# A change to a kernel

A Trainium2 kernel in Tile for eight cores. Each change is traced through the code before it is run; then its result is given, and at the end why.

## The inputs

From the reference program:

~~~python
kernel_name = 'mk_seq_postln_d1_jaxref_r4_da0119'
~~~

The reference program's inputs, by name, type and shape, before any split over the cores:

~~~text
L0_attn_x: bfloat16 [8, 512, 256]
L0_attn_sf_w: bfloat16 [256, 256]
L0_attn_sf_b: bfloat16 [256]
L0_attn_mask: bfloat16 [256, 256]
L0_attn_wq: bfloat16 [256, 256]
L0_attn_bq: bfloat16 [256]
L0_attn_wk: bfloat16 [256, 256]
L0_attn_bk: bfloat16 [256]
L0_attn_wv: bfloat16 [256, 256]
L0_attn_bv: bfloat16 [256]
L0_attn_wo: bfloat16 [256, 256]
L0_attn_bo: bfloat16 [256]
L0_attn_ff1_w: bfloat16 [1024, 256]
L0_attn_ff1_b: bfloat16 [1024]
L0_attn_ff2_w: bfloat16 [256, 1024]
L0_attn_ff2_b: bfloat16 [256]
L0_attn_g1: bfloat16 [256]
L0_attn_b1: bfloat16 [256]
L0_attn_g2: bfloat16 [256]
L0_attn_b2: bfloat16 [256]
L0_attn_g3: bfloat16 [256]
L0_attn_b3: bfloat16 [256]
L0_ffn_centroids: bfloat16 [8, 256]
L0_ffn_ln_g: bfloat16 [8, 256]
L0_ffn_ln_b: bfloat16 [8, 256]
L0_ffn_w1: bfloat16 [8, 1024, 256]
L0_ffn_b1: bfloat16 [8, 1024]
L0_ffn_w2: bfloat16 [8, 256, 1024]
L0_ffn_b2: bfloat16 [8, 256]
~~~

## The kernel

This version passes the check below.

~~~python
import numpy as np
import concourse.bass as bass
from concourse import mybir
from concourse.libnrt import PhysicalAddress, get_dma_mask_from_physical, logical_to_physical_core_id
F32 = mybir.dt.float32
BF = mybir.dt.bfloat16
F16 = mybir.dt.float16
ALU = mybir.AluOpType
ACTF = mybir.ActivationFunctionType
AX = mybir.AxisListType
ALL = ("core_a", "core_b", "hbm")
GROUPS = [list(range(8))]
CAP = 128
SP = 256
def input_shard_spec():
    return {
        "L0_attn_x": (ALL, None, None),
        "L0_attn_ff1_w": (ALL, None),
        "L0_attn_ff2_w": (None, ALL),
        "L0_ffn_w1": (ALL, None, None),
        "L0_ffn_w2": (ALL, None, None),
        "L0_ffn_ln_g": (ALL, None),
        "L0_ffn_ln_b": (ALL, None),
        "L0_ffn_b1": (ALL, None),
    }
def kernel(tc, ins, outs):
    nc = tc.nc
    I = {k.replace("L0_attn_", "").replace("L0_ffn_", "e_"): v[:] for k, v in ins.items()}
    out = outs[0]
    with (
        tc.sbuf_pool(name="keep", bufs=1) as kp,
        tc.sbuf_pool(name="work", bufs=2) as wk,
        tc.psum_pool(name="ps", bufs=1) as ps,
        tc.manual_schedule(engines={mybir.EngineType.PE, mybir.EngineType.DVE, mybir.EngineType.Activation}),
    ):
        ring = [list(range(8)), 0]
        def set_ring(ids):
            ring[0], ring[1] = ids, 0
        def bank(shape, dt, name):
            b = ring[0][ring[1] % len(ring[0])]
            ring[1] += 1
            return ps.tile(shape, dt, name=name, tag="b%d" % b)
        xb = kp.tile([128, 4, 256], BF, name="xb")
        xsrc = I["x"][0].rearrange("(t p) f -> p t f", p=128)
        def load_nat(name, eng):
            t = kp.tile([128, 2, 256], BF, name="n_" + name)
            eng.dma_start(out=t[:], in_=I[name].rearrange("(o p) i -> p o i", p=128))
            return t
        def load_vecs(tile_, names, eng):
            r0 = 0
            for n in names:
                src = I[n]
                src = src.rearrange("(r f) -> r f", f=128) if len(src.shape) == 1 else src.rearrange("e (r f) -> (e r) f", f=128)
                k = src.shape[0]
                eng.dma_start(out=tile_[r0:r0 + k, :], in_=src)
                r0 += k
        ident = kp.tile([128, 128], BF, name="ident")
        nc.gpsimd.memset(ident[:], 0.0)
        nc.gpsimd.affine_select(out=ident[:], in_=ident[:], pattern=[[-1, 128]], compare_op=ALU.not_equal,
                                fill=1.0, base=0, channel_multiplier=1)
        vr0 = kp.tile([4, 128], BF, name="vr0")
        load_vecs(vr0, ["g1", "b1"], nc.scalar)
        nc.sync.dma_start(out=xb[:, 0:2], in_=xsrc[:, 0:2])
        nc.sync.dma_start(out=xb[:, 2:4], in_=xsrc[:, 2:4])
        tc.keep_in_program_order(nc.scalar.preload_act_table(ACTF.Sqrt))
        sfw_n = load_nat("sf_w", nc.sync)
        msk_n = load_nat("mask", nc.sync)
        rowb = kp.tile([1, 4, 256], BF, name="rowb")
        nc.sync.dma_start(out=rowb[:, 0, :], in_=I["sf_b"].unsqueeze(0))
        wq_n = load_nat("wq", nc.sync)
        wk_n = load_nat("wk", nc.sync)
        wv_n = load_nat("wv", nc.sync)
        eps_t = kp.tile([128, 1], F32, name="eps_t")
        nc.gpsimd.memset(eps_t[:], 1e-5)
        ones1 = kp.tile([1, 128], BF, name="ones1")
        nc.gpsimd.memset(ones1[:], 1.0)
        vrA = kp.tile([8, 128], BF, name="vrA")
        load_vecs(vrA, ["g2", "b2", "bq", "bk"], nc.gpsimd)
        ARR = np.zeros((128, 16), np.float32)
        p = np.arange(128)
        ARR[:, 0] = ((p // 16) % 2 == 0)
        ARR[:, 1] = ((p // 16) % 2 == 1)
        for e in range(8):
            ARR[:, 2 + e] = e * SP + p
        cst_d = nc.inline_tensor(ARR)
        cst = kp.tile([128, 16], F32, name="cst")
        nc.gpsimd.dma_start(out=cst[:], in_=cst_d[:])
        vrB = kp.tile([24, 128], BF, name="vrB")
        load_vecs(vrB, ["e_ln_g", "e_ln_b", "e_b1", "g3", "b3", "ff1_b"], nc.gpsimd)
        w1_n = kp.tile([128, 8, 256], BF, name="w1_n", tag="A")
        nc.sync.dma_start(out=w1_n[:], in_=I["e_w1"][0].rearrange("(c p) d -> p c d", p=128))
        w2_n = kp.tile([128, 2, 1024], BF, name="w2_n", tag="B")
        nc.sync.dma_start(out=w2_n[:], in_=I["e_w2"][0].rearrange("(o p) f -> p o f", p=128))
        ff1_n = kp.tile([128, 256], BF, name="ff1_n")
        nc.sync.dma_start(out=ff1_n[:], in_=I["ff1_w"])
        ff2_n = kp.tile([128, 2, 128], BF, name="ff2_n")
        nc.sync.dma_start(out=ff2_n[:], in_=I["ff2_w"].rearrange("(o p) i -> p o i", p=128))
        nc.sync.dma_start(out=rowb[:, 1, :], in_=I["bv"].unsqueeze(0))
        wo_n = load_nat("wo", nc.sync)
        nc.sync.dma_start(out=rowb[:, 2, :], in_=I["bo"].unsqueeze(0))
        nc.sync.dma_start(out=rowb[:, 3, :], in_=I["ff2_b"].unsqueeze(0))
        cen_n = kp.tile([8, 256], BF, name="cen_n")
        nc.sync.dma_start(out=cen_n[:], in_=I["e_centroids"])
        eb2 = kp.tile([8, 256], BF, name="eb2")
        nc.sync.dma_start(out=eb2[:], in_=I["e_b2"])
        caus = kp.tile([128, 128], BF, name="caus")
        nc.gpsimd.memset(caus[:], 1.0)
        nc.gpsimd.affine_select(out=caus[:], in_=caus[:], pattern=[[1, 128]], compare_op=ALU.is_ge,
                                fill=0.0, base=0, channel_multiplier=-1)
        va = kp.tile([128, 4, 16, 17], BF, name="va")
        nc.gpsimd.memset(va[:, :, :, 16:17], 1.0)
        act_copy, dve_copy = nc.scalar.copy, nc.vector.tensor_copy
        def warm(n):
            if n:
                junk = bank([128, 4, 128], F32, "junk")
                for _ in range(n):
                    nc.tensor.matmul(junk[:], lhsT=ident[:], rhs=ident[:].unsqueeze(1).broadcast_to([128, 4, 128]),
                                     start=True, stop=True)
        def ln_stats(src_of, name):
            mv = wk.tile([128, 2, 2], F32, name="mv_" + name, bufs=2)
            sts = []
            for i in range(2):
                st = wk.tile([128, 6], F32, name="st", bufs=4)
                nc.vector.bn_stats(out=st[:], in_=src_of(i))
                sts.append(st)
            for i in range(2):
                nc.vector.bn_aggr(out=mv[:, i, :], in_=sts[i][:])
            return mv
        def ln_sd(mv, name):
            sd = wk.tile([128, 2], F32, name="sd_" + name, bufs=2)
            nc.scalar.activation(out=sd[:], in_=mv[:, :, 1], func=ACTF.Sqrt, bias=eps_t[:], scale=1.0)
            return sd
        def ln_apply(src_of, mv, sd, name):
            rs = wk.tile([128, 2], F32, name="rs_" + name, bufs=2)
            nc.vector.reciprocal(out=rs[:], in_=sd[:])
            xhs = []
            for i in range(2):
                xh = wk.tile([128, 256], BF, name="xh", bufs=4)
                nc.vector.tensor_scalar(out=xh[:], in0=src_of(i), scalar1=mv[:, i, 0:1], scalar2=rs[:, i:i + 1],
                                        op0=ALU.subtract, op1=ALU.mult)
                xhs.append(xh)
            return xhs
        def pair_T(xhs):
            tr = bank([128, 2, 256], BF, "tr")
            for i in range(2):
                for k in range(2):
                    nc.tensor.transpose(out=tr[:, k, i * 128:(i + 1) * 128], in_=xhs[i][:, k * 128:(k + 1) * 128],
                                        identity=ident[:])
            return tr
        def affine_evac(dst, tr, h, g, b):
            for k in range(2):
                nc.scalar.activation(out=dst[:, k, h * 256:(h + 1) * 256], in_=tr[:, k, :], func=ACTF.Identity,
                                     scale=g(k), bias=b(k))
        def weight_T(nat):
            tr = bank([128, 2, 256], BF, "trw")
            for k in range(2):
                for o in range(2):
                    nc.tensor.transpose(out=tr[:, k, o * 128:(o + 1) * 128], in_=nat[:, o, k * 128:(k + 1) * 128],
                                        identity=ident[:])
            return tr
        def weight_out(tr, name, copy):
            wt = kp.tile([128, 2, 256], BF, name="t_" + name)
            copy(out=wt[:], in_=tr[:])
            return wt
        def vec_T(rows, n):
            tr = bank([128, n], BF, "trv")
            nc.tensor.transpose(out=tr[:], in_=rows[:], identity=ident[0:n, 0:n])
            return tr
        def vec_out(tr, n, name):
            c = kp.tile([128, n], F32, name=name)
            nc.vector.tensor_copy(out=c[:], in_=tr[:])
            return c
        def bias_bank(brow, name):
            acc = bank([128, 2, 256], F32, name)
            nc.tensor.matmul(acc[:], lhsT=ones1[:], rhs=rowb[:, brow:brow + 1, :].broadcast_to([1, 2, 256]),
                             start=True, stop=True)
            return acc
        def add_mm(dst, lhsT, rhs):
            nc.tensor.matmul(dst, lhsT=lhsT, rhs=rhs, start=False, stop=True, skip_group_check=True)
        x1 = kp.tile([128, 4, 256], F32, name="x1", tag="G")
        lnT = kp.tile([128, 2, 512], BF, name="ln1T", tag="lnT_a")
        xp = lambda h: (lambda i: xb[:, 2 * h + i])
        x1p = lambda h: (lambda i: x1[:, 2 * h + i])
        warm(5)
        mv0 = ln_stats(xp(0), "a0")
        mv1 = ln_stats(xp(1), "a1")
        sd0, sd1 = ln_sd(mv0, "a0"), ln_sd(mv1, "a1")
        xh0 = ln_apply(xp(0), mv0, sd0, "a0")
        trv0 = vec_T(vr0, 4)
        tr0 = pair_T(xh0)
        c0 = vec_out(trv0, 4, "c0")
        W_n = kp.tile([128, 2, 256], BF, name="W_n")
        nc.vector.tensor_tensor(out=W_n[:], in0=sfw_n[:], in1=msk_n[:], op=ALU.mult)
        xh1 = ln_apply(xp(1), mv1, sd1, "a1")
        trs = weight_T(W_n)
        sfT = weight_out(trs, "sf", dve_copy)
        tr1 = pair_T(xh1)
        g1c, b1c = (lambda k: c0[:, k:k + 1]), (lambda k: c0[:, 2 + k:3 + k])
        affine_evac(lnT, tr0, 0, g1c, b1c)
        affine_evac(lnT, tr1, 1, g1c, b1c)
        accs1 = [bias_bank(0, "acc") for _ in range(2)]
        s2 = []
        trq = weight_T(wq_n)
        for h in range(2):
            for i in range(2):
                t = 2 * h + i
                for k in range(2):
                    add_mm(accs1[h][:, i, :], lnT[:, k, t * 128:(t + 1) * 128], sfT[:, k, :])
        trk = weight_T(wk_n)
        trv = weight_T(wv_n)
        trA = vec_T(vrA, 8)
        def x1_add(h):
            nc.vector.tensor_tensor(out=x1[:, 2 * h:2 * h + 2], in0=accs1[h][:], in1=xb[:, 2 * h:2 * h + 2], op=ALU.add)
        x1_add(0)
        mv0 = ln_stats(x1p(0), "b0")
        wqT = weight_out(trq, "wq", act_copy)
        sd0 = ln_sd(mv0, "b0")
        x1_add(1)
        xh0 = ln_apply(x1p(0), mv0, sd0, "b0")
        mv1 = ln_stats(x1p(1), "b1")
        cA = vec_out(trA, 8, "cA")
        wkT = weight_out(trk, "wk", act_copy)
        sd1 = ln_sd(mv1, "b1")
        xh1 = ln_apply(x1p(1), mv1, sd1, "b1")
        q4b = kp.tile([128, 2], F32, name="q4b")
        nc.vector.tensor_scalar(out=q4b[:], in0=cA[:, 4:6], scalar1=0.25, scalar2=None, op0=ALU.mult)
        kb1 = kp.tile([128, 2], F32, name="kb1")
        nc.vector.tensor_scalar(out=kb1[:], in0=cA[:, 6:8], scalar1=cst[:, 1:2], scalar2=None, op0=ALU.mult)
        ln2T = kp.tile([128, 2, 512], BF, name="ln2T", tag="lnT_b")
        g2c, b2c = (lambda k: cA[:, k:k + 1]), (lambda k: cA[:, 2 + k:3 + k])
        WL = 4096 + 16
        wp = kp.tile([128, WL], BF, name="wp", tag="D")
        w1t = kp.tile([128, 2, 1024], BF, name="w1t", tag="H")
        def w1_block(k, copy):
            trb = bank([128, 1024], BF, "trb")
            for c in range(8):
                nc.tensor.transpose(out=trb[:, c * 128:(c + 1) * 128], in_=w1_n[:, c, k * 128:(k + 1) * 128],
                                    identity=ident[:])
            copy(out=w1t[:, k, :], in_=trb[:])
        def w2_block(h, copy):
            trb = bank([128, 1024], BF, "trb2")
            for cc in range(4):
                for o in range(2):
                    c = 4 * h + cc
                    nc.tensor.transpose(out=trb[:, cc * 256 + o * 128:cc * 256 + (o + 1) * 128],
                                        in_=w2_n[:, o, c * 128:(c + 1) * 128], identity=ident[:])
            copy(out=wp[:, 2048 + h * 1024:2048 + (h + 1) * 1024], in_=trb[:])
        w1_block(0, act_copy)
        affine_evac(ln2T, pair_T(xh0), 0, g2c, b2c)
        w1_block(1, dve_copy)
        affine_evac(ln2T, pair_T(xh1), 1, g2c, b2c)
        wvT = weight_out(trv, "wv", dve_copy)
        ffp = kp.tile([128, 512], BF, name="ffp")
        def ff_block():
            trf = bank([128, 512], BF, "trf")
            for k in range(2):
                nc.tensor.transpose(out=trf[:, k * 128:(k + 1) * 128], in_=ff1_n[:, k * 128:(k + 1) * 128], identity=ident[:])
            for o in range(2):
                nc.tensor.transpose(out=trf[:, 256 + o * 128:256 + (o + 1) * 128], in_=ff2_n[:, o, :], identity=ident[:])
            nc.vector.tensor_copy(out=ffp[:], in_=trf[:])
        def w_finish():
            cB = vec_out(vec_T(vrB, 24), 24, "cB")
            for k in range(2):
                nc.gpsimd.tensor_scalar(out=wp[:, k * 1024:(k + 1) * 1024], in0=w1t[:, k, :], scalar1=cB[:, k:k + 1],
                                        scalar2=None, op0=ALU.mult)
            lbc = kp.tile([128, 2], BF, name="lbc")
            nc.vector.tensor_copy(out=lbc[:], in_=cB[:, 2:4])
            pb1 = bank([128, 8], F32, "pb1")
            for c in range(8):
                for k in range(2):
                    nc.tensor.matmul(pb1[:, c:c + 1], lhsT=w1t[:, k, c * 128:(c + 1) * 128], rhs=lbc[:, k:k + 1],
                                     start=(k == 0), stop=(k == 1))
            b1f = kp.tile([128, 8], F32, name="b1f")
            nc.vector.tensor_tensor(out=b1f[:], in0=pb1[:], in1=cB[:, 4:12], op=ALU.add)
            nc.vector.tensor_copy(out=wp[:, 4096:4104], in_=b1f[:])
            nc.vector.tensor_tensor(out=wp[:, 4104:4112], in0=b1f[:], in1=wp[:, 4096:4104], op=ALU.subtract)
            ffa = kp.tile([128, 8, 512], BF, name="ffa")
            wa = kp.tile([128, 8, WL], BF, name="wa")
            with tc.collective(replica_groups=GROUPS, shared_outs=[ffa[:], wa[:]], sems=2) as cc:
                m0, m1 = cc.sems
                inc0 = cc.remote_dma_broadcast_einops(ffa[:], ffp[:], remote_sem=m0, repeat="R p f -> S p R f")
                inc1 = cc.remote_dma_broadcast_einops(wa[:], wp[:], remote_sem=m1, repeat="R p f -> S p R f")
                cc.wait_inc(m0, inc0, acquire=[ffa[:]])
                cc.wait_inc(m1, inc1, acquire=[wa[:]])
            return cB, ffa, wa
        qT = kp.tile([128, 2, 512], BF, name="qT", tag="I")
        kTm = kp.tile([128, 2, 2, 512], BF, name="kTm", tag="F")
        def qk(o, which):
            pq = bank([128, 512], F32, "pq")
            for k in range(2):
                nc.tensor.matmul(pq[:], lhsT=(wqT if which == "q" else wkT)[:, k, o * 128:(o + 1) * 128], rhs=ln2T[:, k, :],
                                 start=(k == 0), stop=(k == 1))
            if which == "q":
                nc.scalar.activation(out=qT[:, o, :], in_=pq[:], func=ACTF.Identity, scale=0.25, bias=q4b[:, o:o + 1])
            elif which == "k0":
                nc.vector.tensor_scalar(out=kTm[:, 0, o, :], in0=pq[:], scalar1=cA[:, 6 + o:7 + o], scalar2=cst[:, 0:1],
                                        op0=ALU.add, op1=ALU.mult)
            else:
                nc.scalar.activation(out=kTm[:, 1, o, :], in_=pq[:], func=ACTF.Identity, scale=cst[:, 1:2],
                                     bias=kb1[:, o:o + 1])
        def v_proj(hh):
            pv = bias_bank(1, "pv")
            for i in range(2):
                t = 2 * hh + i
                for k in range(2):
                    add_mm(pv[:, i, :], ln2T[:, k, t * 128:(t + 1) * 128], wvT[:, k, :])
            nc.vector.tensor_copy(out=va[:, 2 * hh:2 * hh + 2, :, 0:16], in_=pv[:].rearrange("p t (h d) -> p t h d", d=16))
        ctxn = kp.tile([128, 4, 256], BF, name="ctxn")
        rounds = {}
        def open_round(r):
            att = kp.tile([128, 5120], BF, name="att", tag="att%d" % (r % 2))
            rounds[r] = (att[:, 0:2048].rearrange("p (h k q) -> p h k q", h=4, k=4),
                         att[:, 2048:4096].rearrange("p (h q) -> p h q", h=4),
                         att[:, 4096:5120].rearrange("p (j q) -> p j q", j=4))
        def score_mm(r, dst, j, kc, q0):
            c, par = r // 2, r % 2
            nc.tensor.matmul(dst, lhsT=kTm[32 * j:32 * j + 32, par, c, kc * 128:(kc + 1) * 128],
                             rhs=qT[32 * j:32 * j + 32, c, q0:q0 + dst.shape[1]], start=True, stop=True)
        def scores_diag(r):
            aD = rounds[r][0]
            dt = [bank([128, 4, 128], F32, "sd") for _ in range(4)]
            for kc in range(4):
                for j in range(4):
                    score_mm(r, dt[j][:, kc, :], j, kc, kc * 128)
            for j in range(4):
                nc.vector.scalar_tensor_tensor(out=aD[:, j], in0=dt[j][:], scalar=0.0,
                                               in1=caus[:].unsqueeze(1).broadcast_to([128, 4, 128]),
                                               op0=ALU.max, op1=ALU.mult)
        def scores_off(r, js):
            aO = rounds[r][1]
            ot = {j: bank([128, 512], F32, "so") for j in js}
            for kc, lo, hi in ((0, 0, 384), (2, 384, 512)):
                for j in js:
                    score_mm(r, ot[j][:, lo:hi], j, kc, (kc + 1) * 128)
            for j in js:
                nc.scalar.activation(out=aO[:, j], in_=ot[j][:], func=ACTF.Relu)
        def scores_kc1(r):
            aP = rounds[r][2]
            for j in range(4):
                pt = bank([128, 256], F32, "sp")
                score_mm(r, pt[:], j, 1, 256)
                nc.scalar.activation(out=aP[:, j], in_=pt[:], func=ACTF.Relu)
        def av(r, qcs, cx):
            aD, aO, aP = rounds[r]
            c, par = r // 2, r % 2
            for j in range(4):
                h = 8 * c + 2 * j + par
                for qi, qc in enumerate(qcs):
                    for kc in range(qc + 1):
                        if kc == qc:
                            lhs = aD[:, j, kc, :]
                        elif kc == 0:
                            lhs = aO[:, j, (qc - 1) * 128:qc * 128]
                        elif kc == 2:
                            lhs = aO[:, j, 384:512]
                        else:
                            lhs = aP[:, j, (qc - 2) * 128:(qc - 1) * 128]
                        nc.tensor.matmul(cx[:, qi, j, :], lhsT=lhs, rhs=va[:, kc, h, :], start=(kc == 0), stop=(kc == qc))
        def norm(r, qcs, cx):
            c, par, n = r // 2, r % 2, len(qcs)
            rec = wk.tile([128, n, 4, 1], F32, name="rec%d" % n, bufs=2)
            nc.vector.tensor_scalar(out=rec[:], in0=cx[:, :, :, 16:17], scalar1=1e-9, scalar2=None, op0=ALU.add)
            nc.vector.reciprocal(out=rec[:], in_=rec[:])
            dst = ctxn[:, qcs[0]:qcs[0] + n, c * 128:(c + 1) * 128].rearrange("p t (j s d) -> p t j s d", s=2, d=16)
            nc.vector.tensor_tensor(out=dst[:, :, :, par, :], in0=cx[:, :, :, 0:16],
                                    in1=rec[:].broadcast_to([128, n, 4, 16]), op=ALU.mult)
        def cx_tile(b, n):
            return ps.tile([128, n, 4, 17], F32, name="cx", tag="b%d" % b)
        ctxT = kp.tile([128, 2, 512], BF, name="ctxT")
        def ctx_T(c, hh):
            tr = bank([128, 2, 128], BF, "trc")
            for i in range(2):
                nc.tensor.transpose(out=tr[:, i, :], in_=ctxn[:, 2 * hh + i, c * 128:(c + 1) * 128], identity=ident[:])
            nc.scalar.copy(out=ctxT[:, c, hh * 256:(hh + 1) * 256].rearrange("p (t q) -> p t q", t=2), in_=tr[:])
        ALLQ = (0, 1, 2, 3)
        qk(0, "q")
        qk(0, "k0")
        qk(0, "k1")
        set_ring([0, 1, 2, 3, 4, 5, 6])
        open_round(0)
        scores_diag(0)
        scores_off(0, (0, 1, 2))
        v_proj(0)
        scores_off(0, (3,))
        scores_kc1(0)
        v_proj(1)
        w2_block(0, act_copy)
        w2_block(1, dve_copy)
        ff_block()
        cB, ffa, wa = w_finish()
        for r in range(1, 4):
            open_round(r)
            scores_diag(r)
            scores_off(r, (0, 1, 2))
            cx = cx_tile(7, 4)
            av(r - 1, ALLQ, cx)
            scores_off(r, (3,))
            scores_kc1(r)
            norm(r - 1, ALLQ, cx)
            if r == 1:
                qk(1, "q")
                qk(1, "k0")
                qk(1, "k1")
            if r == 2:
                woT = weight_out(weight_T(wo_n), "wo", dve_copy)
                ctx_T(0, 0)
                ctx_T(0, 1)
        pacc = []
        for h in range(2):
            acc = bias_bank(2, "acc2")
            for i in range(2):
                t = 2 * h + i
                add_mm(acc[:, i, :], ctxT[:, 0, t * 128:(t + 1) * 128], woT[:, 0, :])
            pacc.append(acc)
        cxa, cxb = bank([128, 2, 4, 17], F32, "cxa"), bank([128, 2, 4, 17], F32, "cxb")
        av(3, (0, 1), cxa)
        norm(3, (0, 1), cxa)
        av(3, (2, 3), cxb)
        ctx_T(1, 0)
        norm(3, (2, 3), cxb)
        def wo_finish(h):
            for i in range(2):
                t = 2 * h + i
                add_mm(pacc[h][:, i, :], ctxT[:, 1, t * 128:(t + 1) * 128], woT[:, 1, :])
        wo_finish(0)
        ctx_T(1, 1)
        wo_finish(1)
        triu = kp.tile([128, 128], BF, name="triu")
        nc.gpsimd.memset(triu[:], 1.0)
        nc.gpsimd.affine_select(out=triu[:], in_=triu[:], pattern=[[1, 128]], compare_op=ALU.is_gt,
                                fill=0.0, base=0, channel_multiplier=-1)
        onesb = kp.tile([128, 128], BF, name="onesb")
        nc.gpsimd.memset(onesb[:], 1.0)
        onesh = kp.tile([128, 128], F16, name="onesh")
        nc.gpsimd.memset(onesh[:], 1.0)
        zrow = kp.tile([1, 512], BF, name="zrow")
        nc.gpsimd.memset(zrow[:], 0.0)
        identf = kp.tile([128, 128], F32, name="identf")
        nc.gpsimd.tensor_copy(out=identf[:], in_=ident[:])
        iotah = kp.tile([128, 8, CAP], F16, name="iotah")
        nc.gpsimd.iota(iotah[:], pattern=[[SP, 8], [1, CAP]], base=0, channel_multiplier=0,
                       allow_small_or_imprecise_dtypes=True)
        ecst = kp.tile([128, 4, 8], F32, name="ecst")
        nc.gpsimd.iota(ecst[:], pattern=[[0, 4], [SP, 8]], base=0, channel_multiplier=0,
                       allow_small_or_imprecise_dtypes=True)
        rev8 = kp.tile([128, 4, 8], F32, name="rev8")
        nc.gpsimd.iota(rev8[:], pattern=[[0, 4], [-1, 8]], base=8, channel_multiplier=0,
                       allow_small_or_imprecise_dtypes=True)
        x0f = kp.tile([128, 4, 256], F32, name="x0f")
        x2 = kp.tile([128, 4, 256], F32, name="x2")
        x2p = lambda h: (lambda i: x2[:, 2 * h + i])
        ln3T = kp.tile([128, 2, 512], BF, name="ln3T", tag="lnT_a")
        def x2_add(h):
            nc.vector.tensor_tensor(out=x2[:, 2 * h:2 * h + 2], in0=pacc[h][:], in1=x1[:, 2 * h:2 * h + 2], op=ALU.add)
            for t in (2 * h, 2 * h + 1):
                nc.gpsimd.tensor_tensor(out=x0f[:, t], in0=xb[:, t], in1=x2[:, t], op=ALU.add)
        x2_add(0)
        mv0 = ln_stats(x2p(0), "c0")
        sd0 = ln_sd(mv0, "c0")
        x2_add(1)
        xh0 = ln_apply(x2p(0), mv0, sd0, "c0")
        mv1 = ln_stats(x2p(1), "c1")
        sd1 = ln_sd(mv1, "c1")
        xh1 = ln_apply(x2p(1), mv1, sd1, "c1")
        g3c, b3c = (lambda k: cB[:, 12 + k:13 + k]), (lambda k: cB[:, 14 + k:15 + k])
        f1b = lambda c: cB[:, 16 + c:17 + c]
        csum = kp.tile([8, 1], F32, name="csum")
        nc.vector.reduce_sum(out=csum[:], in_=cen_n[:], axis=AX.X)
        nc.vector.tensor_scalar(out=csum[:], in0=csum[:], scalar1=1.0 / 256, scalar2=None, op0=ALU.mult)
        cen_f = kp.tile([8, 256], F32, name="cen_f")
        nc.vector.tensor_scalar(out=cen_f[:], in0=cen_n[:], scalar1=csum[:], scalar2=None, op0=ALU.subtract)
        cT = kp.tile([128, 2, 8], F32, name="cT")
        def cen_T():
            trc = bank([128, 2, 8], F32, "trcen")
            for k in range(2):
                nc.tensor.transpose(out=trc[:, k, :], in_=cen_f[:, k * 128:(k + 1) * 128], identity=identf[0:8, 0:8])
            nc.scalar.copy(out=cT[:], in_=trc[:])
        set_ring([0, 1, 2, 3, 4, 5, 6])
        aff = ps.tile([128, 4, 8], F32, name="paff", tag="b7")
        warm(4)
        hT = kp.tile([128, 8, 512], BF, name="hT", tag="E")
        def ff1(h, cps):
            for cp in cps:
                ph = bank([128, 2, 256], F32, "ph")
                for ci in range(2):
                    c = 2 * cp + ci
                    for k in range(2):
                        nc.tensor.matmul(ph[:, ci, :], lhsT=ffa[:, c, k * 128:(k + 1) * 128],
                                         rhs=ln3T[:, k, h * 256:(h + 1) * 256], start=(k == 0), stop=(k == 1))
                for ci in range(2):
                    c = 2 * cp + ci
                    dst = hT[:, c, h * 256:(h + 1) * 256]
                    if cp % 2 == 0:
                        nc.scalar.activation(out=dst, in_=ph[:, ci, :], func=ACTF.Relu, bias=f1b(c))
                    else:
                        nc.vector.tensor_scalar(out=dst, in0=ph[:, ci, :], scalar1=f1b(c),
                                                scalar2=0.0, op0=ALU.add, op1=ALU.max)
        u = kp.tile([128, 4, 256], F32, name="u", tag="C")
        x2x = kp.tile([128, 4, 256], F32, name="x2x", tag="A")
        xg = kp.tile([128, 4, 256], BF, name="xg", tag="I")
        xT = kp.tile([128, 2, 512], F32, name="xT", tag="B")
        up = lambda h: (lambda i: u[:, 2 * h + i])
        def ff2(t):
            acc = bank([128, 256], F32, "acc3")
            nc.tensor.matmul(acc[:], lhsT=ones1[:], rhs=rowb[:, 3, :], start=True, stop=False)
            for c in range(8):
                nc.tensor.matmul(acc[:], lhsT=hT[:, c, t * 128:(t + 1) * 128], rhs=ffa[:, c, 256:512],
                                 start=False, stop=(c == 7))
            nc.vector.tensor_tensor(out=u[:, t], in0=acc[:], in1=x0f[:, t], op=ALU.add)
        def u_T(t):
            tr = bank([128, 2, 128], F32, "trx")
            for k in range(2):
                nc.tensor.transpose(out=tr[:, k, :], in_=u[:, t, k * 128:(k + 1) * 128], identity=identf[:])
            nc.scalar.copy(out=xT[:, :, t * 128:(t + 1) * 128], in_=tr[:])
        def raw_aff(t):
            for k in range(2):
                nc.tensor.matmul(aff[:, t, :], lhsT=xT[:, k, t * 128:(t + 1) * 128], rhs=cT[:, k, :],
                                 start=(k == 0), stop=(k == 1))
        r1 = kp.tile([128, 4], F32, name="r1")
        rr4 = kp.tile([128, 4], F32, name="rr4")
        post = {}
        def post_a(h):
            mv = ln_stats(up(h), "post%d" % h)
            post[h] = mv, ln_sd(mv, "post%d" % h)
        def post_b(h):
            mv, sd = post[h]
            r = r1[:, 2 * h:2 * h + 2]
            nc.vector.reciprocal(out=r, in_=sd[:])
            vv = wk.tile([128, 2], F32, name="vv", bufs=2)
            nc.vector.tensor_tensor(out=vv[:], in0=r, in1=r, op=ALU.mult)
            nc.vector.tensor_tensor(out=vv[:], in0=vv[:], in1=mv[:, :, 1], op=ALU.mult)
            sd2 = wk.tile([128, 2], F32, name="sd2", bufs=2)
            nc.scalar.activation(out=sd2[:], in_=vv[:], func=ACTF.Sqrt, bias=eps_t[:], scale=1.0)
            r2 = wk.tile([128, 2], F32, name="r2", bufs=2)
            nc.vector.tensor_scalar(out=r2[:], in0=r, scalar1=2.0, scalar2=None, op0=ALU.mult)
            for i in range(2):
                t = 2 * h + i
                nc.gpsimd.tensor_scalar(out=x2x[:, t], in0=u[:, t], scalar1=mv[:, i, 0:1], scalar2=r2[:, i:i + 1],
                                        op0=ALU.subtract, op1=ALU.mult)
            post[h] = mv, sd2
        def post_c(h):
            mv, sd2 = post[h]
            rr = rr4[:, 2 * h:2 * h + 2]
            nc.vector.reciprocal(out=rr, in_=sd2[:])
            nc.vector.tensor_tensor(out=rr, in0=rr, in1=r1[:, 2 * h:2 * h + 2], op=ALU.mult)
        def post_d(t):
            mv = post[t // 2][0]
            nc.vector.tensor_scalar(out=xg[:, t], in0=u[:, t], scalar1=mv[:, t % 2, 0:1], scalar2=rr4[:, t:t + 1],
                                    op0=ALU.subtract, op1=ALU.mult)
        affine_evac(ln3T, pair_T(xh0), 0, g3c, b3c)
        ff1(0, (0, 1))
        affine_evac(ln3T, pair_T(xh1), 1, g3c, b3c)
        ff1(0, (2, 3))
        ff1(1, (0, 1))
        cen_T()
        ff1(1, (2, 3))
        ff2(0)
        ff2(1)
        post_a(0)
        ff2(2)
        u_T(0)
        u_T(1)
        post_b(0)
        ff2(3)
        raw_aff(0)
        raw_aff(1)
        post_c(0)
        u_T(2)
        post_d(0)
        raw_aff(2)
        warm(1)
        u_T(3)
        post_a(1)
        post_d(1)
        raw_aff(3)
        post_b(1)
        warm(4)
        amax = kp.tile([128, 4, 1], F32, name="amax")
        nc.vector.reduce_max(out=amax[:], in_=aff[:], axis=AX.X)
        eq = kp.tile([128, 4, 8], F32, name="eq")
        nc.vector.tensor_tensor(out=eq[:], in0=aff[:], in1=amax[:].broadcast_to([128, 4, 8]), op=ALU.is_equal)
        nc.vector.tensor_tensor(out=eq[:], in0=eq[:], in1=rev8[:], op=ALU.mult)
        first = kp.tile([128, 4, 1], F32, name="first")
        nc.vector.reduce_max(out=first[:], in_=eq[:], axis=AX.X)
        oneh = kp.tile([128, 4, 8], BF, name="oneh")
        nc.vector.tensor_tensor(out=oneh[:], in0=rev8[:], in1=first[:].broadcast_to([128, 4, 8]), op=ALU.is_equal)
        pcum = bank([128, 4, 8], F32, "pcum")
        nc.tensor.matmul(pcum[:], lhsT=triu[:], rhs=oneh[:], start=True, stop=False)
        for t in range(3):
            m = 3 - t
            nc.tensor.matmul(pcum[:, t + 1:4, :], lhsT=onesb[:], rhs=oneh[:, t:t + 1, :].broadcast_to([128, m, 8]),
                             start=False, stop=(t == 2))
        warm(4)
        post_c(1)
        post_d(2)
        post_d(3)
        posn = kp.tile([128, 4, 8], F32, name="posn")
        nc.vector.scalar_tensor_tensor(out=posn[:], in0=pcum[:], scalar=float(SP - 1), in1=ecst[:], op0=ALU.min, op1=ALU.add)
        nc.vector.tensor_tensor(out=posn[:], in0=posn[:], in1=oneh[:], op=ALU.mult)
        slot = kp.tile([128, 4, 1], F32, name="slot")
        nc.vector.reduce_sum(out=slot[:], in_=posn[:], axis=AX.X)
        P = kp.tile([128, 4, 8, CAP], BF, name="P", tag="D")
        for h in range(2):
            for t in range(4):
                nc.vector.tensor_scalar(out=P[:, t, 4 * h:4 * h + 4], in0=iotah[:, 4 * h:4 * h + 4], scalar1=slot[:, t, :],
                                        scalar2=None, op0=ALU.is_equal)
        alin = kp.tile([128, 4], F32, name="alin")
        nc.gpsimd.tensor_tensor(out=alin[:], in0=amax[:].rearrange("p t o -> p (t o)"), in1=r1[:], op=ALU.mult)
        alpha = kp.tile([128, 4], F32, name="alpha")
        nc.scalar.activation(out=alpha[:], in_=alin[:], func=ACTF.Sigmoid)
        nc.scalar.preload_act_table(ACTF.Sqrt)
        ohT = kp.tile([8, 512], BF, name="ohT")
        set_ring([0, 1, 2, 3, 4, 5])
        accs = [ps.tile([128, 2, 256], F32, name="facc", tag="b%d" % i) for i in (6, 7)]
        xsT = kp.tile([128, 2, 8, CAP], BF, name="xsT", tag="F")
        def gather(h):
            pg = [bank([128, 4, CAP], F32, "pg") for _ in range(2)]
            for t in range(4):
                for k in range(2):
                    nc.tensor.matmul(pg[k][:], lhsT=xg[:, t, k * 128:(k + 1) * 128], rhs=P[:, t, 4 * h:4 * h + 4],
                                     start=(t == 0), stop=(t == 3))
            for k in range(2):
                (dve_copy if k else act_copy)(out=xsT[:, k, 4 * h:4 * h + 4], in_=pg[k][:])
        gather(0)
        gather(1)
        troh = bank([8, 512], BF, "troh")
        for t in range(4):
            nc.tensor.transpose(out=troh[:, t * 128:(t + 1) * 128], in_=oneh[:, t, :], identity=ident[:])
        nc.scalar.copy(out=ohT[:], in_=troh[:])
        b1a = kp.tile([128, 8, 8], F32, name="b1a")
        nc.vector.tensor_tensor(out=b1a[:], in0=wa[:, :, 4096:4104], in1=wa[:, :, 4104:4112], op=ALU.add)
        PT = kp.tile([128, 8, 512], BF, name="PT", tag="E")
        Y = kp.tile([128, 8, 256], BF, name="Y", tag="G")
        sb = kp.tile([128, 512], F16, name="sb")
        def slot_rows():
            psb = bank([128, 512], F32, "psb")
            for t in range(4):
                dg = wk.tile([128, 128], F16, name="dg", bufs=4)
                nc.vector.tensor_scalar(out=dg[:], in0=ident[:], scalar1=slot[:, t, :], scalar2=None, op0=ALU.mult)
                nc.tensor.matmul(psb[:, t * 128:(t + 1) * 128], lhsT=onesh[:], rhs=dg[:], start=True, stop=True)
            nc.scalar.copy(out=sb[:], in_=psb[:])
        def combine_init():
            for i in range(2):
                nc.tensor.matmul(accs[i][:].rearrange("p t f -> p (t f)"), lhsT=zrow[:, 0:128], rhs=zrow[:], start=True, stop=True)
                for j in range(2):
                    t = 2 * i + j
                    nc.tensor.matmul(accs[i][:, j, :], lhsT=ohT[:, t * 128:(t + 1) * 128], rhs=eb2[:], start=False, stop=True,
                                     skip_group_check=True)
        hts = {}
        def mm1(e):
            ht = wk.tile([128, 8, CAP], BF, name="ht", bufs=3)
            b1 = b1a[:, e]
            for g in range(2):
                ph = bank([128, 4, CAP], F32, "ph1")
                for cc in range(4):
                    c = 4 * g + cc
                    for k in range(2):
                        nc.tensor.matmul(ph[:, cc, :], lhsT=wa[:, e, k * 1024 + c * 128:k * 1024 + (c + 1) * 128],
                                         rhs=xsT[:, k, e, :], start=(k == 0), stop=(k == 1))
                for cc in range(4):
                    c = 4 * g + cc
                    if g == 0:
                        nc.scalar.activation(out=ht[:, c, :], in_=ph[:, cc, :], func=ACTF.Relu, bias=b1[:, c:c + 1])
                    else:
                        nc.vector.tensor_scalar(out=ht[:, c, :], in0=ph[:, cc, :], scalar1=b1[:, c:c + 1], scalar2=0.0,
                                                op0=ALU.add, op1=ALU.max)
            hts[e] = ht
        def mm2(e):
            py = bank([128, 256], F32, "py")
            for c in range(8):
                nc.tensor.matmul(py[:], lhsT=hts[e][:, c, :], rhs=wa[:, e, 2048 + c * 256:2048 + (c + 1) * 256],
                                 start=(c == 0), stop=(c == 7))
            nc.scalar.copy(out=Y[:, e, :], in_=py[:])
            nc.vector.tensor_scalar(out=PT[:, e, :], in0=sb[:], scalar1=cst[:, 2 + e:3 + e], scalar2=None,
                                    op0=ALU.is_equal)
        def comb(e):
            for t in range(4):
                nc.tensor.matmul(accs[t // 2][:, t % 2, :], lhsT=PT[:, e, t * 128:(t + 1) * 128], rhs=Y[:, e, :],
                                 start=False, stop=True, skip_group_check=True)
        mm1(0)
        mm1(1)
        slot_rows()
        combine_init()
        mm2(0)
        for e in range(2, 8):
            mm1(e)
            mm2(e - 1)
            comb(e - 2)
        comb(6)
        mm2(7)
        comb(7)
        ob = kp.tile([128, 4, 256], BF, name="ob", tag="H")
        og = [kp.tile([128, 2, 8, 256], BF, name="og", tag="att%d" % i) for i in range(2)]
        fin = {}
        def fin_a(t):
            z = wk.tile([128, 256], F32, name="z", bufs=3)
            nc.vector.scalar_tensor_tensor(out=z[:], in0=accs[t // 2][:, t % 2, :], scalar=alpha[:, t:t + 1], in1=x2x[:, t],
                                           op0=ALU.mult, op1=ALU.add)
            st = wk.tile([128, 6], F32, name="st", bufs=4)
            nc.vector.bn_stats(out=st[:], in_=z[:])
            mv = wk.tile([128, 2], F32, name="mvf", bufs=4)
            nc.vector.bn_aggr(out=mv[:], in_=st[:])
            sd = wk.tile([128, 1], F32, name="sdf", bufs=4)
            nc.scalar.activation(out=sd[:], in_=mv[:, 1:2], func=ACTF.Sqrt, bias=eps_t[:], scale=1.0)
            fin[t] = z, mv, sd
        def fin_b(t):
            z, mv, sd = fin[t]
            rs = wk.tile([128, 1], F32, name="rsf", bufs=4)
            nc.vector.reciprocal(out=rs[:], in_=sd[:])
            nc.vector.tensor_scalar(out=ob[:, t], in0=z[:], scalar1=mv[:, 0:1], scalar2=rs[:],
                                    op0=ALU.subtract, op1=ALU.mult)
        fin_a(0)
        for t in range(1, 4):
            fin_a(t)
            fin_b(t - 1)
        fin_b(3)
        dst = out.rearrange("r (t p) f -> t p r f", p=128)
        n_eng = None
        with tc.collective(replica_groups=GROUPS, shared_outs=[og[0][:], og[1][:]], sems=4) as cc:
            for arm in tc.SwitchCoreId([mybir.EngineType.Pool, mybir.EngineType.SP], n=256):
                rank = arm.logical % 8
                here = lambda r: logical_to_physical_core_id(arm.logical - rank + r, arm.node_id_4, trn_type="TRN2")
                if rank == 0:
                    cc.wait_entry_barrier(synchronizes=[og[0][:], og[1][:]])
                    for t in range(4):
                        nc.sync.dma_start(out=dst[t][:, 0], in_=ob[:, t])
                        n = sum(get_dma_mask_from_physical(here(r), here(0)).bit_count() for r in range(1, 8))
                        cc.wait_inc(cc.sems[t], n, acquire=[og[t // 2][:, t % 2]])
                        nc.sync.dma_start(out=dst[t][:, 1:8], in_=og[t // 2][:, t % 2, 1:8])
                else:
                    to = PhysicalAddress.from_phys(here(0), node_id=arm.node_id_4)
                    for t in range(4):
                        cc.remote_dma(og[t // 2][:, t % 2, rank], ob[:, t], remote_sem=cc.sems[t], pid=to.pnc,
                                      routing_id=to.rid, dma_engine_mask=get_dma_mask_from_physical(here(rank), here(0)))
~~~

## The check

Each version is built for the chip and then run in the instruction-level simulator with its race detector on. The run must end, and the outputs must be finite and agree with the reference within bounds. A version can fail by a data race, a semaphore race, a deadlock, NaN or inf, wrong values, a read of memory that it has not written, or a refusal by the build. The simulator fills memory that was never written with NaN and refuses most reads of bytes that still belong to an earlier tile. Tile gives a tile its slot at its first write; tiles of one tag take their slots in the order in which the code first writes them, while other ready work may be reordered; a deadlock over slots is found when the kernel is built.

## Change 1, to the kernel above

~~~diff
--- before.py
+++ after.py
@@ -97,7 +97,8 @@
         nc.sync.dma_start(out=ff2_n[:], in_=I["ff2_w"].rearrange("(o p) i -> p o i", p=128))
         nc.sync.dma_start(out=rowb[:, 1, :], in_=I["bv"].unsqueeze(0))
         wo_n = load_nat("wo", nc.sync)
-        nc.sync.dma_start(out=rowb[:, 2, :], in_=I["bo"].unsqueeze(0))
+        bo_bc = kp.tile([128, 256], BF, name="bo_bc")
+        nc.sync.dma_start(out=bo_bc[:], in_=I["bo"].unsqueeze(0).broadcast_to([128, 256]))
         nc.sync.dma_start(out=rowb[:, 3, :], in_=I["ff2_b"].unsqueeze(0))
         cen_n = kp.tile([8, 256], BF, name="cen_n")
         nc.sync.dma_start(out=cen_n[:], in_=I["e_centroids"])
@@ -107,7 +108,8 @@
         nc.gpsimd.memset(caus[:], 1.0)
         nc.gpsimd.affine_select(out=caus[:], in_=caus[:], pattern=[[1, 128]], compare_op=ALU.is_ge,
                                 fill=0.0, base=0, channel_multiplier=-1)
-        va = kp.tile([128, 4, 16, 17], BF, name="va")
+        va = kp.tile([128, 4, 16, 32], BF, name="va")
+        nc.gpsimd.memset(va[:, :, :, 17:32], 0.0)
         nc.gpsimd.memset(va[:, :, :, 16:17], 1.0)
         act_copy, dve_copy = nc.scalar.copy, nc.vector.tensor_copy
         def warm(n):
@@ -140,17 +142,20 @@
                                         op0=ALU.subtract, op1=ALU.mult)
                 xhs.append(xh)
             return xhs
-        def pair_T(xhs):
-            tr = bank([128, 2, 256], BF, "tr")
-            for i in range(2):
+        def pair_T(xhs, dst, h, g, b, dve=True):
+            trs = [bank([128, 256], BF, "tr") for _ in range(2)]
+            for k in range(2):
+                for i in range(2):
+                    nc.tensor.transpose(out=trs[k][:, i * 128:(i + 1) * 128], in_=xhs[i][:, k * 128:(k + 1) * 128],
+                                        identity=ident[:])
+            def evac():
                 for k in range(2):
-                    nc.tensor.transpose(out=tr[:, k, i * 128:(i + 1) * 128], in_=xhs[i][:, k * 128:(k + 1) * 128],
-                                        identity=ident[:])
-            return tr
-        def affine_evac(dst, tr, h, g, b):
-            for k in range(2):
-                nc.scalar.activation(out=dst[:, k, h * 256:(h + 1) * 256], in_=tr[:, k, :], func=ACTF.Identity,
-                                     scale=g(k), bias=b(k))
+                    d = dst[:, k, h * 256:(h + 1) * 256]
+                    if k and dve:
+                        nc.vector.tensor_scalar(out=d, in0=trs[k][:], scalar1=g(k), scalar2=b(k), op0=ALU.mult, op1=ALU.add)
+                    else:
+                        nc.scalar.activation(out=d, in_=trs[k][:], func=ACTF.Identity, scale=g(k), bias=b(k))
+            return evac
         def weight_T(nat):
             tr = bank([128, 2, 256], BF, "trw")
             for k in range(2):
@@ -187,17 +192,17 @@
         sd0, sd1 = ln_sd(mv0, "a0"), ln_sd(mv1, "a1")
         xh0 = ln_apply(xp(0), mv0, sd0, "a0")
         trv0 = vec_T(vr0, 4)
-        tr0 = pair_T(xh0)
+        g1c, b1c = (lambda k: c0[:, k:k + 1]), (lambda k: c0[:, 2 + k:3 + k])
+        ev0 = pair_T(xh0, lnT, 0, g1c, b1c, dve=False)
         c0 = vec_out(trv0, 4, "c0")
         W_n = kp.tile([128, 2, 256], BF, name="W_n")
         nc.vector.tensor_tensor(out=W_n[:], in0=sfw_n[:], in1=msk_n[:], op=ALU.mult)
         xh1 = ln_apply(xp(1), mv1, sd1, "a1")
         trs = weight_T(W_n)
         sfT = weight_out(trs, "sf", dve_copy)
-        tr1 = pair_T(xh1)
-        g1c, b1c = (lambda k: c0[:, k:k + 1]), (lambda k: c0[:, 2 + k:3 + k])
-        affine_evac(lnT, tr0, 0, g1c, b1c)
-        affine_evac(lnT, tr1, 1, g1c, b1c)
+        ev1 = pair_T(xh1, lnT, 1, g1c, b1c)
+        ev0()
+        ev1()
         accs1 = [bias_bank(0, "acc") for _ in range(2)]
         s2 = []
         trq = weight_T(wq_n)
@@ -231,24 +236,33 @@
         WL = 4096 + 16
         wp = kp.tile([128, WL], BF, name="wp", tag="D")
         w1t = kp.tile([128, 2, 1024], BF, name="w1t", tag="H")
-        def w1_block(k, copy):
+        def w1_T(k):
             trb = bank([128, 1024], BF, "trb")
             for c in range(8):
                 nc.tensor.transpose(out=trb[:, c * 128:(c + 1) * 128], in_=w1_n[:, c, k * 128:(k + 1) * 128],
                                     identity=ident[:])
+            return trb
+        def w1_block(k, copy):
+            trb = w1_T(k)
             copy(out=w1t[:, k, :], in_=trb[:])
-        def w2_block(h, copy):
+        def w2_T(h):
             trb = bank([128, 1024], BF, "trb2")
             for cc in range(4):
                 for o in range(2):
                     c = 4 * h + cc
                     nc.tensor.transpose(out=trb[:, cc * 256 + o * 128:cc * 256 + (o + 1) * 128],
                                         in_=w2_n[:, o, c * 128:(c + 1) * 128], identity=ident[:])
+            return trb
+        def w2_block(h, copy):
+            trb = w2_T(h)
             copy(out=wp[:, 2048 + h * 1024:2048 + (h + 1) * 1024], in_=trb[:])
         w1_block(0, act_copy)
-        affine_evac(ln2T, pair_T(xh0), 0, g2c, b2c)
-        w1_block(1, dve_copy)
-        affine_evac(ln2T, pair_T(xh1), 1, g2c, b2c)
+        tb1 = w1_T(1)
+        tb2 = w2_T(0)
+        pair_T(xh0, ln2T, 0, g2c, b2c, dve=False)()
+        pair_T(xh1, ln2T, 1, g2c, b2c)()
+        dve_copy(out=w1t[:, 1, :], in_=tb1[:])
+        dve_copy(out=wp[:, 2048:3072], in_=tb2[:])
         wvT = weight_out(trv, "wv", dve_copy)
         ffp = kp.tile([128, 512], BF, name="ffp")
         def ff_block():
@@ -365,7 +379,7 @@
             nc.vector.tensor_tensor(out=dst[:, :, :, par, :], in0=cx[:, :, :, 0:16],
                                     in1=rec[:].broadcast_to([128, n, 4, 16]), op=ALU.mult)
         def cx_tile(b, n):
-            return ps.tile([128, n, 4, 17], F32, name="cx", tag="b%d" % b)
+            return ps.tile([128, n, 4, 32], F32, name="cx", tag="b%d" % b)
         ctxT = kp.tile([128, 2, 512], BF, name="ctxT")
         def ctx_T(c, hh):
             tr = bank([128, 2, 128], BF, "trc")
@@ -373,6 +387,7 @@
                 nc.tensor.transpose(out=tr[:, i, :], in_=ctxn[:, 2 * hh + i, c * 128:(c + 1) * 128], identity=ident[:])
             nc.scalar.copy(out=ctxT[:, c, hh * 256:(hh + 1) * 256].rearrange("p (t q) -> p t q", t=2), in_=tr[:])
         ALLQ = (0, 1, 2, 3)
+        x1b = kp.tile([128, 4, 256], F32, name="x1b", tag="A")
         qk(0, "q")
         qk(0, "k0")
         qk(0, "k1")
@@ -384,19 +399,12 @@
         scores_off(0, (3,))
         scores_kc1(0)
         v_proj(1)
-        w2_block(0, act_copy)
-        w2_block(1, dve_copy)
-        ff_block()
-        cB, ffa, wa = w_finish()
         for r in range(1, 4):
             open_round(r)
             scores_diag(r)
             scores_off(r, (0, 1, 2))
             cx = cx_tile(7, 4)
             av(r - 1, ALLQ, cx)
-            scores_off(r, (3,))
-            scores_kc1(r)
-            norm(r - 1, ALLQ, cx)
             if r == 1:
                 qk(1, "q")
                 qk(1, "k0")
@@ -405,26 +413,33 @@
                 woT = weight_out(weight_T(wo_n), "wo", dve_copy)
                 ctx_T(0, 0)
                 ctx_T(0, 1)
-        pacc = []
-        for h in range(2):
-            acc = bias_bank(2, "acc2")
-            for i in range(2):
-                t = 2 * h + i
-                add_mm(acc[:, i, :], ctxT[:, 0, t * 128:(t + 1) * 128], woT[:, 0, :])
-            pacc.append(acc)
-        cxa, cxb = bank([128, 2, 4, 17], F32, "cxa"), bank([128, 2, 4, 17], F32, "cxb")
+            scores_off(r, (3,))
+            scores_kc1(r)
+            norm(r - 1, ALLQ, cx)
+            if r == 1:
+                ff_block()
+                w2_block(1, dve_copy)
+                cB, ffa, wa = w_finish()
+            else:
+                warm(1)
+        cxa, cxb = bank([128, 2, 4, 32], F32, "cxa"), bank([128, 2, 4, 32], F32, "cxb")
         av(3, (0, 1), cxa)
         norm(3, (0, 1), cxa)
         av(3, (2, 3), cxb)
         ctx_T(1, 0)
         norm(3, (2, 3), cxb)
-        def wo_finish(h):
-            for i in range(2):
-                t = 2 * h + i
-                add_mm(pacc[h][:, i, :], ctxT[:, 1, t * 128:(t + 1) * 128], woT[:, 1, :])
-        wo_finish(0)
+        pacc = {}
+        def wo_proj(h):
+            for t in (2 * h, 2 * h + 1):
+                pacc[t] = bank([128, 256], F32, "acc2")
+                for c in range(2):
+                    nc.tensor.matmul(pacc[t][:], lhsT=ctxT[:, c, t * 128:(t + 1) * 128], rhs=woT[:, c, :],
+                                     start=(c == 0), stop=(c == 1))
+        wo_proj(0)
         ctx_T(1, 1)
-        wo_finish(1)
+        wo_proj(1)
+        for t in range(4):
+            nc.gpsimd.tensor_tensor(out=x1b[:, t], in0=x1[:, t], in1=bo_bc[:], op=ALU.add)
         triu = kp.tile([128, 128], BF, name="triu")
         nc.gpsimd.memset(triu[:], 1.0)
         nc.gpsimd.affine_select(out=triu[:], in_=triu[:], pattern=[[1, 128]], compare_op=ALU.is_gt,
@@ -451,8 +466,8 @@
         x2p = lambda h: (lambda i: x2[:, 2 * h + i])
         ln3T = kp.tile([128, 2, 512], BF, name="ln3T", tag="lnT_a")
         def x2_add(h):
-            nc.vector.tensor_tensor(out=x2[:, 2 * h:2 * h + 2], in0=pacc[h][:], in1=x1[:, 2 * h:2 * h + 2], op=ALU.add)
             for t in (2 * h, 2 * h + 1):
+                nc.vector.tensor_tensor(out=x2[:, t], in0=pacc[t][:], in1=x1b[:, t], op=ALU.add)
                 nc.gpsimd.tensor_tensor(out=x0f[:, t], in0=xb[:, t], in1=x2[:, t], op=ALU.add)
         x2_add(0)
         mv0 = ln_stats(x2p(0), "c0")
@@ -547,9 +562,9 @@
             mv = post[t // 2][0]
             nc.vector.tensor_scalar(out=xg[:, t], in0=u[:, t], scalar1=mv[:, t % 2, 0:1], scalar2=rr4[:, t:t + 1],
                                     op0=ALU.subtract, op1=ALU.mult)
-        affine_evac(ln3T, pair_T(xh0), 0, g3c, b3c)
+        pair_T(xh0, ln3T, 0, g3c, b3c)()
         ff1(0, (0, 1))
-        affine_evac(ln3T, pair_T(xh1), 1, g3c, b3c)
+        pair_T(xh1, ln3T, 1, g3c, b3c)()
         ff1(0, (2, 3))
         ff1(1, (0, 1))
         cen_T()
~~~

### Trace

1. Hunks in order.
- `rowb[:, 2, :]` load replaced by `bo_bc` [128,256] BF, a broadcast DMA on SP.
- `va` widened from 17 to 32 columns, with a memset of 17:32.
- `pair_T` now takes two banks per call and returns `evac`; the k=1 half goes to DVE unless `dve=False`. `affine_evac` is gone.
- LN1 section uses `ev0`, `ev1`.
- `w1_T`, `w2_T` are split out; `tb1`, `tb2` are held across two `pair_T` calls, and their copies follow.
- `cx_tile` widened to 32 columns.
- `x1b` F32 [128,4,256] on tag "A".
- `w2_block`, `ff_block`, `w_finish` move inside round r=1; `scores_off(r, (3,))`, `scores_kc1`, `norm` move after the projections; `warm(1)` in later rounds.
- `pacc` becomes four single-tile banks; `x1b` adds run on GpSimd; `x2_add` works per tile.
- LN3 calls use the new `pair_T`.

2. `bo_bc`. Its source is `I["bo"].unsqueeze(0).broadcast_to([128, 256])`, a repeated source; the Trainium skill's DMA page lets a source repeat. BF to BF means no cast, so SP may issue it. Row 2 of `rowb` loses its writer; the surviving readers are `bias_bank(0)`, `bias_bank(1)` and `rowb[:, 3, :]`. None reads row 2.

3. `va` and `cx`. Columns 0:16 come from `v_proj`, 16 from the memset of 1.0, and 17:32 from the memset of 0.0, so all 32 columns of `rhs=va[:, kc, h, :]` are written. `cx` is 4·4·32·4 = 2048 bytes, exactly one bank. The output `cx[:, qi, j, :]` has 32 columns, matching. `norm` reads 0:16 and 16:17 only. The shapes agree.

4. `ev0` is built before `c0` exists. The lambdas are called only inside `evac`, and `ev0()` stands after `c0 = vec_out(...)`, so the late binding resolves.

5. Ring, initially `list(range(8))`, counted by call to `bank`. `warm(5)`: index 0, b0. `trv0`: b1. `pair_T(xh0)`: b2, b3. `weight_T(W_n)`: b4. `pair_T(xh1)`: b5, b6. The two `accs1`: b7, b0. `trq`: index 9, b1. `trk`: index 10, b2. `trv`: index 11, b3. `trA`: index 12, b4.

Releases for these reuses: b0 junk has no reader; b1 `trv0` is read by `c0` on DVE; b2 and b3 are read by `ev0` on ACT; b4 by the `sfT` copy on DVE. All those readers are issued earlier, and none waits on the new tiles.

6. Ring continued. `w1_block(0, act_copy)`: index 13, b5. `tb1`: index 14, b6. `tb2`: index 15, b7. `pair_T(xh0, ln2T, ...)`: indices 16 and 17, b0 and b1. `pair_T(xh1, ln2T, 1, g2c, b2c)`: indices 18 and 19, b2 and b3.

Earlier occupants: b5 and b6 were read by `ev1`; b7 by `x1_add(0)`; b0 by `x1_add(1)`; b1 by `wqT` on ACT; b2 by `wkT` on ACT. Each reader stands earlier in the code.

Question: who reads the occupant of b3, and where? The occupant is `trv`, from `trv = weight_T(wv_n)`. Its only reader is `wvT = weight_out(trv, "wv", dve_copy)`. That line stands after `pair_T(xh1, ln2T, 1, g2c, b2c)()`, after `dve_copy(out=w1t[:, 1, :], in_=tb1[:])` and after the copy of `tb2`.

7. Following that. The pool is `tc.psum_pool(name="ps", bufs=1)`, so tag "b3" has one slot. `trs[1]` of `pair_T(xh1)` gets the slot at its first transpose, which must come after `trv` is released, hence after the `wvT` copy on DVE.

The default `dve=True` makes the k=1 evacuation `nc.vector.tensor_scalar(out=d, in0=trs[k][:], ...)`, a DVE instruction reading `trs[1]`, issued before the `wvT` copy. DVE is among the engines of `tc.manual_schedule(engines={PE, DVE, Activation})`, so its instructions stay in written order.

The cycle is therefore: PE transpose into `trs[1]` waits for `wvT`'s read of b3; `wvT` waits behind the DVE `tensor_scalar`; that `tensor_scalar` waits for the PE transpose. No instruction outside the cycle can free b3, because `trv` has no other reader.

8. Could the count be off by one? `bank` is called once per `warm`, since `junk` is made outside the loop; `vec_T`, `weight_T`, `bias_bank`, `w1_T` and `w2_T` each call it once, and `pair_T` twice. The distance from `trv` (11) to the second tile of `pair_T(xh1)` is trA, w1, tb1, tb2, two, two: 1+1+1+1+2+2 = 8, a full turn of the eight-bank ring.

In the version before the change the same span ran from `trv` at index 9 (b1) through trA, w1, tr, w1, tr at index 14 (b6), so `trv` was not yet lapped. The added banks produce the lap.

9. Remaining places. Tag "A": `w1_n` (4096 B) is last read by `w1_T(1)`, `x1b` (4096 B) is written after `wo_proj(1)` and last read in `x2_add(1)`, and `x2x` is written in `post_b`; no loop among those three. `x1b` adds use SBUF operands only, legal on GpSimd. `wp[:, 2048:3072]` comes from `tb2`, 3072:4096 from `w2_block(1)`, and 0:2048 from `w_finish`; all precede the broadcast. `cB` is bound at r=1, before `g3c` uses it.

10. Weighing. Operands, shapes and data coverage close. The certain fault is the slot cycle on b3 between `trv` and the second tile of `pair_T(xh1)`, closed by DVE's written order. It holds on every schedule that keeps that order and would surface when slots are assigned at build, before any value is computed. The forecast is a deadlock.

Verdict before the run: it deadlocks (chance of passing: 4 in 100).

### Result

The version deadlocked.

~~~text
concourse.bass_interp.DeadlockException: Deadlock detected!
Tile tr_350 (needed by I-353, InstMatmult from kernel.py::149) is waiting for a slot of tag 'b3' of pool 'ps' (bufs=1); all of that tag's slots are held by trw_261.
If the tiles on a line above must be live at the same time, raise bufs= for their tag or give some of them another tag.
Core 0, ins I-354, InstMatmult from kernel.py::149 deadlocked waiting for instruction I-353, InstMatmult from kernel.py::149 to start in instruction I-354
Core 0, ins I-356, InstTensorScalarPtr from kernel.py::155 deadlocked waiting for instruction I-354, InstMatmult from kernel.py::149 to complete in instruction I-356
Core 0, ins I-356, InstTensorScalarPtr from kernel.py::155 deadlocked waiting for instruction I-353, InstMatmult from kernel.py::149 to complete in instruction I-356
Core 0, ins I-357, InstTensorCopy from kernel.py::264 deadlocked waiting for instruction I-356, InstTensorScalarPtr from kernel.py::155 to start in instruction I-357
Core 0, ins I-358, InstTensorCopy from kernel.py::265 deadlocked waiting for instruction I-357, InstTensorCopy from kernel.py::264 to start in instruction I-358
Core 0, ins I-360, InstTensorCopy from kernel.py::168 deadlocked waiting for instruction I-358, InstTensorCopy from kernel.py::265 to start in instruction I-360
Core 0, ins I-368, InstMatmult from kernel.py::305 deadlocked waiting for instruction I-354, InstMatmult from kernel.py::149 to start in instruction I-368
Core 0, ins I-369, InstMatmult from kernel.py::305 deadlocked waiting for instruction I-356, InstTensorScalarPtr from kernel.py::155 to complete in instruction I-369
Core 0, ins I-369, InstMatmult from kernel.py::305 deadlocked waiting for instruction I-368, InstMatmult from kernel.py::305 to start in instruction I-369
Core 0, ins I-370, InstActivation from kernel.py::308 deadlocked waiting for instruction I-369, Ins
~~~

## Trying a fix

Step 7 found it: `trw_261` is `trv`, `tr_350` the second tile for `xh1`, I-356 the DVE evacuation, I-360 the late `wvT` copy. That copy must precede the pair. Likewise misplaced, `ctx_T(0, ...)` reads `ctxn` before `norm(1)` writes it; it must follow `norm`.

~~~diff
--- before.py
+++ after.py
@@ -261,8 +261,8 @@
         tb2 = w2_T(0)
         pair_T(xh0, ln2T, 0, g2c, b2c, dve=False)()
+        wvT = weight_out(trv, "wv", dve_copy)
         pair_T(xh1, ln2T, 1, g2c, b2c)()
         dve_copy(out=w1t[:, 1, :], in_=tb1[:])
         dve_copy(out=wp[:, 2048:3072], in_=tb2[:])
-        wvT = weight_out(trv, "wv", dve_copy)
         ffp = kp.tile([128, 512], BF, name="ffp")
         def ff_block():
@@ -412,9 +412,10 @@
             if r == 2:
                 woT = weight_out(weight_T(wo_n), "wo", dve_copy)
-                ctx_T(0, 0)
-                ctx_T(0, 1)
             scores_off(r, (3,))
             scores_kc1(r)
             norm(r - 1, ALLQ, cx)
+            if r == 2:
+                ctx_T(0, 0)
+                ctx_T(0, 1)
             if r == 1:
                 ff_block()
~~~

The `wvT` copy needs only finished transposes, so b3 is freed before the pair asks for it. With `norm(1)` first, both halves of the `ctxn` columns are written before transposition. The moved `ctx_T` calls take b4 and b5, whose occupants are already read; `warm(1)` takes b6, and the four `pacc` tiles take b2, b3, b5 and b6. No new tile is added. The remaining risk is another fault that the deadlock hid. Chance of passing: 88 in 100.

The patched version passed the check.

The run confirms that both moves together pass; it tested neither alone, and the patched version was not run on a chip. The patch removes the cycle and keeps the change except for two places in the order: the `wvT` copy now stands ahead of the second pair, and `ctx_T(0, ...)` stands after `norm` again. The second pair's `b3` tile still waits for the `wvT` copy, which no longer waits for that pair. The copy could also stand before `w1_block(0, act_copy)`.

## Why change 1 failed

The rule is one slot per tag, from `bufs=1`, plus the written order that `tc.manual_schedule` keeps on DVE: the reader that frees a slot may not stand behind a DVE instruction that needs the slot's next tile. Before the change, the span from `trv` at index 9 to the last tile at index 14 made no full turn of eight, and `affine_evac` ran on ACT.

The second rule is that a read takes what earlier lines have written: `norm(1)` placed after `ctx_T(0, ...)` cannot supply the columns that it transposes. Before the change `norm(r - 1, ALLQ, cx)` stood ahead of the `ctx_T` calls in the round.

On a chip. The build stops while the instructions are being ordered, so no program exists and nothing reaches a chip.

The trace in hindsight. The forecast was right, by the right cause. Steps 5 to 8 decided it; the recount gives the same indices, 11 and 19, and 9 and 14 for the version before the change.

Step 10 is false in "data coverage close". At r=2 the failing version runs `ctx_T(0, 0)` and `ctx_T(0, 1)` before `norm(r - 1, ALLQ, cx)`. `ctx_T(0, ...)` reads columns 0:128 of `ctxn`; `norm(1)` writes their `par` 1 half, so that half is unwritten at the read. The deadlock masked this second fault, and no run showed it alone.

To carry over. When a change adds bank calls to a ring of one-slot tags, or moves a reader, recount the distance from each tile still unread to the next call on its bank, and check that its reader does not wait, by engine order or by data, directly or through other instructions, for anything that needs the new tile. When a write such as `norm` moves later in a loop, check every reader of its buffer.
